# A change to a kernel

A Trainium2 kernel in raw Bass. Each change is traced through the code before it is run; then its result is given, and at the end why.

## The inputs

From the reference program:

~~~python
kernel_name = 'mk_decoder_preln_d1_seqx_r4_77c778'
~~~

The reference program's inputs, by name, type and shape:

~~~text
x: float32 [2, 1024, 256]
ctx_1024: float32 [2, 154, 256]
L0_attn_Wq: float32 [256, 256]
L0_attn_bq: float32 [256]
L0_attn_Wk: float32 [256, 256]
L0_attn_bk: float32 [256]
L0_attn_Wv: float32 [256, 256]
L0_attn_bv: float32 [256]
L0_xattn_g1: float32 [256]
L0_xattn_b1: float32 [256]
L0_xattn_g2: float32 [256]
L0_xattn_b2: float32 [256]
L0_xattn_Wq: float32 [256, 512]
L0_xattn_Wkv: float32 [256, 1024]
L0_xattn_Wout: float32 [512, 256]
L0_xattn_bout: float32 [256]
L0_ffn_Wr: float32 [256, 8]
L0_ffn_br: float32 [8]
L0_ffn_W1: float32 [8, 256, 256]
L0_ffn_b1: float32 [8, 256]
L0_ffn_W2: float32 [8, 256, 256]
L0_ffn_b2: float32 [8, 256]
~~~

## The kernel

This version passes the check below. Parts that the changes do not touch are left out, as marked.

~~~python
from contextlib import ExitStack
import concourse.bass as bass
from concourse import mybir
ALU = mybir.AluOpType
ACT = mybir.ActivationFunctionType
AX = mybir.AxisListType.X
F32 = mybir.dt.float32
F32R = mybir.dt.float32r
BF16 = mybir.dt.bfloat16
I32 = mybir.dt.int32
P = 128
B, S, D = 2, 1024, 256
M = 154
CT = 77
H, DH = 8, 64
E = 8
KB = D // P
TB = S // P
T = B * TB
N = B * S
CAP = N // E
REM = M - P
HG = 4
RK = HG * REM
# ... lines 25 to 27 left out
EPS = 1e-5
# ... lines 29 to 32 left out
def at(off, n):
    return slice(off, off + n) if isinstance(off, int) else bass.ds(off, n)
def batch_of(t):
    return t // TB if isinstance(t, int) else (t >> 3).with_bounds(min_val=0, max_val=B - 1)
def known_zero(t):
    return isinstance(t, int) and t == 0
def build(nc, x, ctx_in, Wq, bq, Wk, bk, Wv, bv, g1, b1, g2, b2, WqX, Wkv, Wout, bout, Wr, br, W1, fb1, W2, fb2, out):
# ... lines 40 to 45 left out
    with ExitStack() as whole:
        def sem(ctx, name):
            return ctx.enter_context(nc.semaphore(name))
# ... lines 49 to 61 left out
        ps = whole.enter_context(nc.psum_tensor("ps", [P, 8, 512], F32))
# ... lines 63 to 73 left out
        (xr,), end = lay(end, [("xr", [P, T * D], F32)])
# ... lines 75 to 78 left out
        xr3 = xr[:].rearrange("p (t c) -> p t c", c=D)
# ... lines 80 to 95 left out
        (kTh, kTl, vTh, vTl, vremh, vreml, woh, wol, wvh, wvl, xh, bvb, init, g2c, cst, cmv, crs, xst, xmv, xnm, xrs, qk), _ = lay(TEMP, [
            ("kTh", [P, 4, B * M], F32R), ("kTl", [P, 4, B * M], F32R), ("vTh", [P, 4, B * M], F32R), ("vTl", [P, 4, B * M], F32R),
            ("vremh", [P, B, 4, RK], F32R), ("vreml", [P, B, 4, RK], F32R),
            ("woh", [P, 4, D], F32R), ("wol", [P, 4, D], F32R),
            ("wvh", [P, KB, D + 2], F32R), ("wvl", [P, KB, D + 2], F32R),
            ("xh", [P, 2, D], F32), ("bvb", [P, D], F32), ("init", [P, REC], F32), ("g2c", [P, 2 * KB], F32),
            ("cst", [CT, 4, 6], F32), ("cmv", [CT, 4, 2], F32), ("crs", [CT, 4], F32),
            ("xst", [P, T, 6], F32), ("xmv", [P, T, 2], F32), ("xnm", [P, T], F32), ("xrs", [P, T], F32), ("qk", [P, 1], F32)])
        with ExitStack() as ph:
# ... lines 105 to 155 left out
            def _(sp):
                wkv_in = Wkv.rearrange("(k p) e -> p k e", p=P)
                sp.dma_start(ctx_n[:], ctx_in.rearrange("b (a p) d -> p (b a) d", p=CT)).then_inc(Q["ctx_ld"], 16)
                sp.dma_start(xr3[:, 0:4, :], X[:, 0:4, :]).then_inc(x_in[0], 16)
                sp.dma_start(wqr[:], Wq.rearrange("(k p) e -> p k e", p=P)).then_inc(Q["wq_ld"], 16)
                sp.dma_start(wkr[:], Wk.rearrange("(k p) e -> p k e", p=P)).then_inc(Q["wk_ld"], 16)
                sp.dma_start(bqb[:], row(bq).broadcast_to([P, D])).then_inc(Q["bias_ld"], 16)
                sp.dma_start(bkb[:], row(bk).broadcast_to([P, D])).then_inc(Q["bias_ld"], 16)
# ... lines 164 to 169 left out
                sp.dma_start(xr3[:, 4:8, :], X[:, 4:8, :]).then_inc(x_in[1], 16)
                sp.dma_start(wo[:], Wout.rearrange("(j p) d -> p j d", p=P)).then_inc(Q["wo_ld"], 16)
                for c in range(2, 4):
                    sp.dma_start(xr3[:, 4 * c:4 * c + 4, :], X[:, 4 * c:4 * c + 4, :]).then_inc(x_in[c], 16)
                sp.dma_start(bvb[:], row(bv).broadcast_to([P, D])).then_inc(Q["bv_ld"], 16)
# ... lines 175 to 179 left out
            def _(pool):
# ... lines 181 to 197 left out
                def split_lo(n):
                    hi, raw, lo = splits[n][1:]
                    pool.wait_ge(Q["split_hi"], n + 1)
                    g.tensor_tensor(lo, raw, hi.bitcast(F32), ALU.subtract).then_inc(Q["split_done"], 1)
                def values_of_rest():
                    pool.wait_ge(Q["rem_zero"], 2)
# ... lines 204 to 215 stand in the diff
                    if t == 2:
                        split_lo(0)
                        split_lo(1)
                    if t == 3:
                        split_lo(2)
                    if t == 4:
                        for z in (vremh, vreml):
                            g.memset(z[:].bitcast(F32), 0.0).then_inc(Q["rem_zero"], 1)
                    if t == 5:
                        split_lo(3)
                        g.memset(init[:], 0.0).then_inc(Q["init_done"], 1)
# ... lines 227 to 243 stand in the diff
                def split_high(n):
                    ld, hi, raw = splits[n][:3]
                    act.wait_ge(Q[ld], 16)
                    a(hi, raw, ACT.Copy).then_inc(Q["split_hi"], 1)
                for q in items:
# ... lines 249 to 253 left out
                    if q == ("kv", 0):
                        split_high(2)
                        act.wait_ge(Q["dots_done"], 5)
                        for k in range(KB):
                            a(wvh[:, k, D:D + 2], wqbk[:, k:k + 1].broadcast_to([P, 2]), ACT.Copy).then_inc(Q["wcol_hi"], 1)
                    if q == ("T", 3):
                        split_high(3)
                    if kind == "T":
                        act.wait_ge(Q["xt_mm"], t + 1)
                        b, o = t // TB, (t % TB) * P
                        dst = xhTh[:].rearrange("p (b k n) -> p b k n", b=B, k=KB)[:, b, :, o:o + P]
                        a(dst, ps[:, t % 2, 0:D].rearrange("p (k n) -> p k n", k=KB), ACT.Copy).then_inc(Q["xt_hi"], 1)
                    elif kind == "V":
                        act.wait_ge(Q["v_mm"], t + 1)
                        a(Vh[:, t * D:(t + 1) * D], ps[:, 2 + t % 2, 0:D], ACT.Copy).then_inc(Q["v_hi"], 1)
                    else:
                        act.wait_ge(Q["unit_mm"], number[q] + 1)
                        if kind == "cn":
                            act.wait_ge(Q["g2_ld"], 32)
                            a(cnf[:, t, :], ps[:, 4 + number[q] % 4, 0:B * M], ACT.Identity, bias=g2c[:, KB + t:KB + t + 1],
                              scale=g2c[:, t:t + 1]).then_inc(Q["cn_aff"], 1)
                            act.wait_ge(Q["cn_aff"], t + 1)
                        src, hi, lo = pieces(q)
                        a(hi, src, ACT.Copy).then_inc(Q["unit_hi"], 1)
            @block.vector
            def _(dve):
                v = nc.vector
                def x_stats(tiles):
                    for t in tiles:
# ... lines 283 to 285 left out
                        v.bn_stats(xst[:, t, :], xr3[:, t, :]).then_inc(Q["xstat"], 1)
                        if t % 4 == 3:
                            for i in range(4 * c, t + 1):
                                dve.wait_ge(Q["xstat"], 4 * c + i + 1)
                                v.bn_aggr(xmv[:, i, :], xst[:, i, :]).then_inc(Q["xstat"], 1)
                            dve.wait_ge(Q["xstat"], 8 * c + 8)
                            v.tensor_scalar(xmv[:, 4 * c:t + 1, 1], xmv[:, 4 * c:t + 1, 1], EPS, None, ALU.add).then_inc(Q["xvar"], 1)
                            v.tensor_scalar(xnm[:, 4 * c:t + 1], xmv[:, 4 * c:t + 1, 0], -1.0, None, ALU.mult).then_inc(Q["xvar"], 1)
                def unit_low(q):
                    dve.wait_ge(Q["unit_hi"], number[q] + 1)
                    src, hi, lo = pieces(q)
                    v.tensor_tensor(lo, src, hi.bitcast(F32), ALU.subtract).then_inc(Q["unit_lo"], 1)
                dve.wait_ge(Q["ctx_ld"], 16)
                for a in range(4):
                    v.bn_stats(cst[:, a, :], ctx_n[:, a, :]).then_inc(Q["cstat"], 1)
                for a in range(4):
                    dve.wait_ge(Q["cstat"], 4 + a)
                    v.bn_aggr(cmv[:, a, :], cst[:, a, :]).then_inc(Q["cstat"], 1)
                dve.wait_ge(Q["cstat"], 8)
                v.tensor_scalar(cmv[:, :, 1], cmv[:, :, 1], EPS, None, ALU.add).then_inc(Q["cvar"], 1)
# ... lines 306 to 309 left out
                for a in range(4):
                    v.tensor_scalar(ctx_n[:, a, :], ctx_n[:, a, :], cmv[:, a, 0:1], crs[:, a:a + 1],
                                    ALU.subtract, ALU.mult).then_inc(Q["cz"], 1)
                dve.wait_ge(Q["bias_ld"], 32)
                for n, (w, bias, to) in enumerate(((wqr[:, 0, :], bkb, wqbk[:, 0:1]), (wqr[:, 1, :], bkb, wqbk[:, 1:2]),
                                                   (wkr[:, 0, :], bqb, cb[:, 0:1]), (wkr[:, 1, :], bqb, cb[:, 1:2]),
                                                   (bqb[:], bkb, qk[:]))):
                    v.tensor_tensor_reduce(prod[:, n, :], w, bias[:], 1.0, 0.0, ALU.mult, ALU.add, to).then_inc(Q["dots_done"], 1)
                dve.wait_ge(Q["dots_done"], 5)
                for q in items:
# ... lines 320 to 322 left out
                    if q == ("kv", 0):
                        dve.wait_ge(Q["wcol_hi"], 2)
                        for k in range(KB):
                            v.tensor_tensor(wvl[:, k, D:D + 2], wqbk[:, k:k + 1].broadcast_to([P, 2]), wvh[:, k, D:D + 2].bitcast(F32),
                                            ALU.subtract).then_inc(Q["wcol_lo"], 1)
# ... lines 328 to 333 left out
                    if kind == "T":
# ... lines 335 to 337 left out
                        v.tensor_tensor(lo, ps[:, t % 2, 0:D].rearrange("p (k n) -> p k n", k=KB), hi.bitcast(F32), ALU.subtract).then_inc(Q["xt_lo"], 1)
                    elif kind == "V":
# ... lines 340 to 342 left out
                        v.tensor_tensor(u[:, t:t + 1], ps[:, 2 + t % 2, D:D + 1], qk[:], ALU.add).then_inc(Q["v_lo"], 1)
# ... lines 344 to 346 left out
            def _(pe):
                def product(o, a, b, first=True, last=True):
                    nc.tensor.matmul(o, a[0], b[0], start=first, stop=False)
                    nc.tensor.matmul(o, a[0], b[1], start=False, stop=False)
                    return nc.tensor.matmul(o, a[1], b[0], start=False, stop=last)
                def unit(q):
# ... lines 353 to 369 left out
                    elif kind == "am":
                        k = q[1]
                        pe.wait_ge(Q["unit_lo"], 2)
                        for e in range(KB):
                            d = slice(k * P, (k + 1) * P)
                            last = product(bank[:, 0:D], (aqh[:, e, d], aql[:, e, d]), (akh[:, e, :], akl[:, e, :]), e == 0, e == KB - 1)
# ... lines 376 to 380 left out
                    elif kind == "kv":
# ... lines 382 to 386 left out
                        w = slice(q[1] * P, (q[1] + 1) * P)
                        for k in range(KB):
                            last = product(bank[:, 0:B * M], (wkvh[:, k, w], wkvl[:, k, w]), (cnTh[:, k, :], cnTl[:, k, :]), k == 0, k == KB - 1)
                    elif kind == "kw":
                        _, k, h = q
                        pe.wait_ge(Q["unit_lo"], number[("kv", 3)] + 1)
                        r, d = slice(64 * (h % 2), 64 * (h % 2) + 64), slice(k * P, (k + 1) * P)
                        last = product(bank[:, 0:B * M], (wqTh[r, h // 2, d], wqTl[r, h // 2, d]), (kTh[r, h // 2, :], kTl[r, h // 2, :]))
                    elif kind == "vw":
                        _, b, j = q
                        pe.wait_ge(Q["unit_lo"], number[("kv", 7)] + 1)
                        pe.wait_ge(Q["split_done"], 4)
                        for n, h in enumerate(VWG[j]):
                            r = slice(64 * (h % 2), 64 * (h % 2) + 64)
                            m = slice(b * M, b * M + P)
# ... lines 402 to 408 stand in the diff
                                               j % 2 == 0, j % 2 == 1)
                    last.then_inc(Q["unit_mm"], 1)
                pe.wait_ge(Q["ident_done"], 2)
                for q in items:
                    t = q[1]
                    if q[0] == "T":
                        pe.wait_ge(Q["xh_done"], t + 1)
                        if t >= 2:
                            pe.wait_ge(Q["xt_lo"], t - 1)
                        for k in range(KB):
                            last = nc.tensor.transpose(ps[:, t % 2, k * P:(k + 1) * P], xh[:, t % 2, k * P:(k + 1) * P], ident[:])
                        last.then_inc(Q["xt_mm"], 1)
                    elif q[0] == "V":
# ... lines 422 to 427 left out
                        for k in range(KB):
                            o = ((t // TB) * KB + k) * S + (t % TB) * P
                            last = product(ps[:, 2 + t % 2, 0:D + 2], (xhTh[:, o:o + P], xhTl[:, o:o + P]), (wvh[:, k, :], wvl[:, k, :]), k == 0, k == KB - 1)
# ... lines 431 to 435 left out
        with ExitStack() as ph:
            (GTh, GTl, Pr, PTh, PTl, P2, P2r, P2Th, P2Tl, x1s, x2s, rec, zn, xnTh, xnTl, z3, z3T, g1b, b1b, boutb, wr, brb, desc, base, sm, racc, oh, idx), _ = lay(TEMP, [
# ... lines 438 to 468 left out
            st3, r3s, v3 = sm[:, 48:54], (sm[:, 54:55], sm[:, 112:113]), sm[:, 55:56]
# ... lines 470 to 503 left out
            def p2t_of(t):
                return (P2Thz, P2Tlz) if isinstance(t, int) and t == T - 1 else (P2Th, P2Tl)
# ... lines 506 to 510 left out
            def bank(i):
                return ps[:, i, :]
            def out_bank(t):
                return bank(6 if isinstance(t, int) and t == T - 1 else 3)
# ... lines 515 to 523 left out
            def live(t):
                return not isinstance(t, int) or 0 <= t < T
            @block.sync
            def _(sp):
                sp.dma_start(g1b[:], row(g1).broadcast_to([P, D])).then_inc(Q["par_ld"], 16)
                sp.dma_start(b1b[:], row(b1).broadcast_to([P, D])).then_inc(Q["par_ld"], 16)
                sp.dma_start(boutb[:], row(bout).broadcast_to([P, D])).then_inc(Q["par_ld"], 16)
                sp.dma_start(wr[:], Wr.rearrange("(k p) e -> p k e", p=P)).then_inc(Q["par_ld"], 16)
                sp.dma_start(brb[:], row(br).broadcast_to([P, E])).then_inc(Q["par_ld"], 16)
                def rows_out(t):
                    sp.wait_ge(Q["rec_x"], t + 1)
                    sp.dma_start(OUT[at(t * P, P), :], rec[:, 0:D]).then_inc(Q["x2_out"], 16)
                with sp.Fori(0, TB) as t:
                    rows_out(t)
                for half in range(2):
                    for n, w in enumerate((W1, W2)):
                        sp.dma_start(W[n, 2, half][:].rearrange("p e (k f) -> p e k f", k=KB),
                                     w[half * (E // 2):(half + 1) * (E // 2)].rearrange("e (k p) f -> p e k f", p=P)).then_inc(w_ld[n, half], 16)
# ... lines 542 to 545 left out
            def _(pe):
                def mm(o, a, b, first=False, last=False):
                    return nc.tensor.matmul(o, a, b, start=first, stop=last)
                def product(o, a, b, first=True, last=True):
                    mm(o, a[0], b[0], first)
                    mm(o, a[0], b[1])
                    return mm(o, a[1], b[0], False, last)
# ... lines 553 to 561 left out
                def p_turn(t):
# ... lines 563 to 567 left out
                    if not isinstance(t, int) or t >= 3:
                        pe.wait_ge(Q["x2_done"], t - 2)
# ... lines 570 to 573 left out
                def p2_turn(t):
# ... lines 575 to 577 left out
                    for n in range(NBLK):
                        if n < H:
                            src, rows = p2_of(t)[0][:, n * M:n * M + P], P
                        else:
                            h = (n - H) * HG
                            src = p2_of(t)[1][:, h:h + HG, :].rearrange("p h m -> p (h m)")
                            rows = RK
# ... lines 585 to 601 left out
                def z3_turn(t):
                    if isinstance(t, int) and t == T - 1:
                        pe.wait_ge(Q["lg_done"], T - 1)
                    pe.wait_ge(Q["z3_done"], t + 1)
# ... lines 606 to 610 left out
                def pv(t):
                    b = batch_of(t)
                    for n in range(TB):
                        if n % 4 == 0:
                            pe.wait_ge(Q["tp_lo"], 2 * t + n // 4 + 1)
                        if n == 0 and (not isinstance(t, int) or t >= 2):
                            pe.wait_ge(Q["t2_lo"], 3 * (t - 1) - 2)
# ... lines 618 to 628 left out
                def scores(t):
                    pe.wait_ge(Q["g_lo"], t + 1)
                    if not isinstance(t, int) or t >= 3:
                        pe.wait_ge(Q["t2_lo"], 3 * (t - 2) if not isinstance(t, int) or t - 2 <= T else 3 * T)
# ... lines 633 to 638 left out
                def count(t, sim_tile):
# ... lines 640 to 642 left out
                    mm(bank(7)[:, 0:E], ones[:], racc[:], False, True).then_inc(Q["cnt_mm"], 1)
                def outp(t, blocks):
                    b = batch_of(t)
                    o_bank = out_bank(t)
                    p2h, p2l = p2t_of(t)
                    for n in blocks:
                        if n == 0:
                            pe.wait_ge(Q["tp_lo"], 2 * T if isinstance(t, int) and t + 3 > T else 2 * (t + 3))
                        if n % 4 == 0:
                            pe.wait_ge(Q["t2_lo"], 3 * t + n // 4 + 1)
                        rows = P if n < H else RK
# ... lines 654 to 657 left out
                    if NBLK - 1 in blocks:
                        last.then_inc(Q["out_mm"], 1)
# ... lines 660 to 720 left out
            def _(act):
# ... lines 722 to 726 left out
                def p2_hi(t):
                    for g in range(3):
                        act.wait_ge(Q["t2_mm"], 3 * t + g + 1)
                        rows, n = (P, 512) if g < 2 else (RK, 256)
                        a(p2t_of(t)[0][0:rows, g * 512:g * 512 + n], bank(g)[0:rows, 0:n], ACT.Copy).then_inc(Q["t2_hi"], 1)
# ... lines 732 to 739 left out
                def record(t):
# ... lines 741 to 743 left out
                    act.wait_ge(Q["mv3_done"], t + 1)
                    a(rec[:, 0:D + 1], x2s[:, 0:D + 1], ACT.Copy).then_inc(Q["rec_x"], 1)
# ... lines 746 to 764 left out
                def weights_hi(s):
                    for share in shares[s]:
                        for i in share:
                            e, n = order[i]
                            act.wait_ge(w_ld[n, e // (E // 2)], 16)
# ... lines 770 to 807 left out
            def _(pool):
                g = nc.gpsimd
                g.memset(racc[:], 0.0).then_inc(Q["const_c"], 1)
                g.iota(q8, pattern=[[1, E]], base=0, channel_multiplier=0, allow_small_or_imprecise_dtypes=True).then_inc(Q["const_c"], 1)
                pool.wait_ge(Q["const_c"], 2)
                g.tensor_scalar(desc[:], q8, -1.0, float(E), ALU.mult, ALU.add).then_inc(Q["const_c"], 1)
                g.tensor_scalar(base[:], q8, float(CAP), 0.0, ALU.mult, ALU.add).then_inc(Q["const_c"], 1)
                last_row = pool.to_reg(N - 1)
                pool.wait_ge(Q["par_ld"], 80)
                def affine(t):
# ... lines 818 to 820 left out
                    g.tensor_tensor(zn[:], zn[:], g1b[:], ALU.mult).then_inc(Q["zg_done"], 1)
                    pool.wait_ge(Q["zg_done"], t + 1)
                    g.tensor_tensor(zn[:], zn[:], b1b[:], ALU.add).then_inc(Q["zn_done"], 1)
                def residual(t):
                    g.tensor_tensor(xr[:, at(t * D, D)], x1s[:], boutb[:], ALU.add).then_inc(Q["xb_done"], 1)
                def norm(t):
# ... lines 827 to 831 left out
                    g.tensor_tensor(p2r[:], p3[:, :, P:M], r3d.broadcast_to([P, H, REM]), ALU.mult).then_inc(Q["p2_done"], 1)
# ... lines 833 to 839 left out
                def rstd3(t):
                    pool.wait_ge(Q["v3_done"], t + 1)
                    g.tensor_tensor(r3_of(t), v3, mhalf[:, 0:1], ALU.pow).then_inc(Q["r3_done"], 1)
                def weights_lo(s):
                    for i in shares[s][0]:
                        pool.wait_ge(w_hi, i + 1)
                        g.tensor_tensor(piece(i, 1), piece(i, 2), piece(i, 0).bitcast(F32), ALU.subtract).then_inc(w_pool, 1)
# ... lines 847 to 875 left out
            def _(dve):
                v = nc.vector
                def p_lo(t):
                    for h in range(2):
                        dve.wait_ge(Q["tp_hi"], 2 * t + h + 1)
# ... lines 881 to 893 stand in the diff
                        h0, h1 = SIMG[g]
                        v.tensor_reduce(mx2[:, h0:h1], bank(5 + g)[:, 0:(h1 - h0) * M].rearrange("p (h m) -> p h m", m=M), AX,
                                        ALU.max).then_inc(Q["max2"], 1)
                        dve.wait_ge(Q["max2"], 3 * t + g + 1)
                        v.tensor_scalar(nb2[:, h0:h1], mx2[:, h0:h1], -P2SC, None, ALU.mult).then_inc(Q["nb2_done"], 1)
# ... lines 899 to 901 left out
                def x1_route1(t, r):
                    if live(t):
                        dve.wait_ge(Q["pv_mm"], t + 1)
                        dve.wait_ge(Q["rs_done"], t + 1)
                        if not known_zero(t):
                            dve.wait_ge(Q["xb_done"], t)
                        v.scalar_tensor_tensor(out=x1s[:], in0=bank(0)[:, 0:D], scalar=rs, in1=xr[:, at(t * D, D)], op0=ALU.mult,
                                               op1=ALU.add).then_inc(Q["x1_done"], 1)
                    if live(r):
                        if known_zero(r):
                            dve.wait_ge(Q["par_ld"], 80)
                        dve.wait_ge(Q["lg_mm"], r + 1)
                        v.tensor_tensor(lg, bank(4)[:, 0:E], brb[:], ALU.add).then_inc(Q["lg_done"], 1)
                    if live(t):
                        dve.wait_ge(Q["x1_done"], t + 1)
                        dve.nop(nofuse=True)
                        v.bn_stats(st1, x1s[:]).then_inc(Q["st1_done"], 1)
# ... lines 919 to 921 left out
                    if live(t):
                        dve.wait_ge(Q["st1_done"], t + 1)
                        dve.nop(nofuse=True)
                        v.bn_aggr(mv1, st1).then_inc(Q["mv1_done"], 1)
                    if live(r):
                        dve.wait_ge(Q["mx3_done"], r + 1)
                        v.tensor_scalar(nmx3, mx3, -1.0, None, ALU.mult).then_inc(Q["nmx3_done"], 1)
                    if live(t):
                        dve.wait_ge(Q["mv1_done"], t + 1)
                        v.tensor_scalar(v1, mv1[:, 1:2], 1.0 + EPS, EPS * EPS, ALU.mult, ALU.add).then_inc(Q["v1_done"], 1)
                def zee(t):
# ... lines 933 to 935 left out
                    v.tensor_scalar(zn[:], x1s[:], mv1[:, 0:1], r1, ALU.subtract, ALU.mult).then_inc(Q["z_done"], 1)
# ... lines 937 to 939 left out
                def route2(t):
                    dve.wait_ge(Q["e8_done"], t + 1)
                    v.scalar_tensor_tensor(out=w8, in0=e8, scalar=1.0, in1=desc[:], op0=ALU.is_ge, op1=ALU.mult).then_inc(Q["w8_done"], 1)
                    dve.wait_ge(Q["rec_x"], t + 1)
                    v.tensor_copy(rec[:, REC - 1:REC].bitcast(I32), tokens[:, at(t, 1)]).then_inc(Q["token_set"], 1)
# ... lines 945 to 951 left out
                    v.tensor_tensor(rec[:, D + 1:D + 2], r3_of(t), gt, ALU.mult).then_inc(Q["rg_done"], 1)
                def smax(t):
# ... lines 954 to 956 left out
                    ut = u[:, at(t, 1)]
                    v.tensor_tensor(sh, mx, ut, ALU.add).then_inc(Q["s_sh"], 1)
                    dve.wait_ge(Q["s_sh"], t + 1)
                    v.tensor_scalar(nb, sh, ut, -PSC, ALU.subtract, ALU.mult).then_inc(Q["s_nb"], 1)
                def place(t):
                    dve.wait_ge(Q["cnt_mm"], t + 1)
                    cnt = bank(7)[:, 0:E]
                    v.tensor_scalar(far, cnt, float(CAP), FAR, ALU.is_ge, ALU.mult).then_inc(Q["far_done"], 1)
                    v.tensor_tensor(pb, cnt, base[:], ALU.add).then_inc(Q["pb_done"], 1)
                    v.tensor_tensor(racc[:], racc[:], oh[:], ALU.add).then_inc(Q["racc_done"], 1)
                    dve.wait_ge(Q["far_done"], t + 1)
                    dve.wait_ge(Q["pb_done"], t + 1)
                    v.tensor_tensor(far, far, pb, ALU.add).then_inc(Q["q1_done"], 1)
                    dve.wait_ge(Q["q1_done"], t + 1)
                    v.tensor_tensor(far, far, oh[:], ALU.mult).then_inc(Q["q2_done"], 1)
                    dve.wait_ge(Q["q2_done"], t + 1)
                    v.tensor_reduce(slot_at, far, AX, ALU.add).then_inc(Q["slot_done"], 1)
                    dve.wait_ge(Q["slot_done"], t + 1)
                    dve.wait_ge(Q["rg_done"], t + 1)
                    dve.wait_ge(Q["racc_done"], t + 1)
                    if not known_zero(t):
                        dve.wait_ge(Q["idx_read"], t)
                    v.tensor_copy(idx[:], slot_at).then_inc(Q["idx_done"], 1)
# ... lines 980 to 1000 stand in the diff
                        last = v.scalar_tensor_tensor(out=GTl[:, k, :], in0=bank(4)[:, k * P:(k + 1) * P], scalar=cb[:, k:k + 1],
                                                      in1=GTh[:, k, :].bitcast(F32), op0=ALU.add, op1=ALU.subtract)
                    last.then_inc(Q["g_lo"], 1)
                def zee3(t):
                    dve.wait_ge(Q["r3_done"], t + 1)
                    v.tensor_scalar(z3[:], x2s[:, 0:D], x2s[:, D:D + 1], r3_of(t), ALU.subtract, ALU.mult).then_inc(Q["z3_done"], 1)
                def weights_lo(s):
                    for i in shares[s][1]:
# ... lines 1009 to 1016 stand in the diff
                        max2(s - 2)
                    if live(s - 4):
                        z3t_copy(s - 4)
                    x1_route1(s - 1, s - 4)
                    if live(s - 2):
# ... lines 1022 to 1024 left out
                    if live(s - 4):
                        route2(s - 4)
                    smax(s)
                    if live(s - 4):
                        place(s - 4)
                    if live(s - 1):
# ... lines 1031 to 1051 stand in the diff
                weights_lo(T)
                max2(T - 1)
# ... lines 1054 to 1068 stand in the diff
                route2(T - 2)
                place(T - 2)
                z3t_copy(T - 1)
                x1_route1(T, T - 1)
                route2(T - 1)
                place(T - 1)
        with ExitStack() as ph:
            things = [("b2r", [P, E * D], F32), ("b1c", [P, E * KB], F32), ("b1rows", [E * KB, P], F32)]
            for j in range(2):
                things += [(f"xg{j}", [P, 2, D], F32), (f"dTh{j}", [P, KB, CAP], F32R), (f"dTl{j}", [P, KB, CAP], F32R),
                           (f"hf{j}", [P, KB, CAP], F32), (f"hTh{j}", [P, KB, CAP], F32R), (f"hTl{j}", [P, KB, CAP], F32R),
                           (f"res{j}", [P, 2, D], F32)]
            (b2r, b1c, b1rows, *by_parity), _ = lay(TEMP, things)
            xg, dTh, dTl, hf, hTh, hTl, res = zip(by_parity[:7], by_parity[7:])
            rec = []
            for half in range(2):
                made, _ = lay(VW_AT + 4 * D * NBLK * (2 * half + 1), [(f"rec{e}", [P, 2, REC], F32) for e in range(4 * half, 4 * half + 4)])
                rec += made
            b1_ld = sem(ph, "b1_ld")
            b2_ld = sem(ph, "b2_ld")
            rec_ld = [sem(ph, f"rec_ld{e}") for e in range(E)]
            token_out = [sem(ph, f"token_out{j}") for j in range(2)]
            names = "b1_mm b1_done xg_done xt_mm dt_hi dt_lo h_mm hf_done ht_hi ht_lo o_mm t_done res_done".split()
            R = {n: sem(ph, "e_" + n) for n in names}
            block = ph.enter_context(nc.Block())
            def steps(slot):
                for s in range(E + 2):
                    slot(s)
            def here(e):
                return 0 <= e < E
# ... lines 1099 to 1101 left out
            def _(sp):
                sp.dma_start(b1rows[:], fb1.rearrange("e (k p) -> (e k) p", p=P)).then_inc(b1_ld, 16)
                for e in range(0, E, 2):
                    sp.dma_start(rec[e][:], slots[e * CAP:(e + 1) * CAP, :].rearrange("(i p) c -> p i c", p=P)).then_inc(rec_ld[e], 16)
                sp.dma_start(b2r[:], fb2.rearrange("(a e) d -> a (e d)", a=1).broadcast_to([P, E * D])).then_inc(b2_ld, 16)
            @block.tensor
            def _(pe):
                def product(o, a, b, first, last):
                    nc.tensor.matmul(o, a[0], b[0], start=first, stop=False)
                    nc.tensor.matmul(o, a[0], b[1], start=False, stop=False)
                    return nc.tensor.matmul(o, a[1], b[0], start=False, stop=last)
                pe.wait_ge(b1_ld, 16)
                nc.tensor.transpose(ps[:, 6, 0:E * KB], b1rows[:], ident[0:E * KB, 0:E * KB]).then_inc(R["b1_mm"], 1)
                def first(e):
                    j = e % 2
                    wh, wl = w_of(0, e)
                    pe.wait_ge(R["dt_lo"], e + 1)
                    if e >= 2:
                        pe.wait_ge(R["hf_done"], e - 1)
                    for f in range(KB):
                        for k in range(KB):
                            c = slice(k * D + f * P, k * D + (f + 1) * P)
                            last = product(ps[:, 2 + j, f * CAP:(f + 1) * CAP], (wh[:, c], wl[:, c]),
                                           (dTh[j][:, k, :], dTl[j][:, k, :]), k == 0, k == KB - 1)
                    last.then_inc(R["h_mm"], 1)
                def turn(e):
                    j = e % 2
                    pe.wait_ge(R["xg_done"], 2 * e + 2)
                    if e >= 2:
                        pe.wait_ge(R["dt_lo"], e - 1)
                    for k in range(KB):
                        for i in range(2):
                            o = k * CAP + i * P
                            last = nc.tensor.transpose(ps[:, j, o:o + P], xg[j][:, i, k * P:(k + 1) * P], ident[:])
                    last.then_inc(R["xt_mm"], 1)
                def second(e):
                    j = e % 2
                    wh, wl = w_of(1, e)
                    pe.wait_ge(R["ht_lo"], e + 1)
                    if e >= 2:
                        pe.wait_ge(R["t_done"], 2 * e - 2)
                    for i in range(2):
                        for f in range(KB):
# ... lines 1145 to 1151 stand in the diff
                    if here(s):
                        turn(s)
                    if here(s - 2):
                        second(s - 2)
                steps(slot)
            @block.scalar
            def _(act):
                a = nc.scalar.activation
                for e in range(1, E, 2):
                    act.dma_start(rec[e][:], slots[e * CAP:(e + 1) * CAP, :].rearrange("(i p) c -> p i c", p=P)).then_inc(rec_ld[e], 16)
                act.wait_ge(R["b1_mm"], 1)
                a(b1c[:], ps[:, 6, 0:E * KB], ACT.Copy).then_inc(R["b1_done"], 1)
                act.wait_ge(R["b1_done"], 1)
                def slot(s):
                    if here(s - 1):
                        e, j = s - 1, (s - 1) % 2
                        act.wait_ge(R["h_mm"], e + 1)
                        for f in range(KB):
                            last = a(hf[j][:, f, :], ps[:, 2 + j, f * CAP:(f + 1) * CAP], ACT.Relu,
                                     bias=b1c[:, e * KB + f:e * KB + f + 1], scale=1.0)
                        last.then_inc(R["hf_done"], 1)
                    if here(s):
                        j = s % 2
                        act.wait_ge(R["xt_mm"], s + 1)
                        a(dTh[j][:], ps[:, j, :].rearrange("p (k c) -> p k c", k=KB), ACT.Copy).then_inc(R["dt_hi"], 1)
                    if here(s - 1):
                        act.wait_ge(R["hf_done"], s)
                        j = (s - 1) % 2
                        a(hTh[j][:], hf[j][:], ACT.Copy).then_inc(R["ht_hi"], 1)
                steps(slot)
            @block.vector
            def _(dve):
                v = nc.vector
# ... lines 1185 to 1192 stand in the diff
                def slot(s):
                    if here(s):
                        j = s % 2
# ... lines 1196 to 1203 stand in the diff
                        v.tensor_tensor(hTl[j][:], hf[j][:], hTh[j][:].bitcast(F32), ALU.subtract).then_inc(R["ht_lo"], 1)
                    if here(s - 2):
                        e, j = s - 2, s % 2
                        if e == 0:
# ... lines 1208 to 1228 stand in the diff
                        g.indirect_dma_start(out=OUT, out_offset=bass.IndirectOffsetOnAxis(ap=tok, axis=0),
                                             in_=res[e % 2][:, i, :], in_offset=None, bounds_check=last_row,
                                             oob_is_err=False).then_inc(token_out[e % 2], 16)
                for j in range(2):
                    pool.wait_ge(token_out[j], 16 * E)
# ... lines 1234 to 1236 left out
def kernel(**inputs):
# ... lines 1238 to 1246 left out
    args.append(nc.dram_tensor("out_rows", (B, S, D), F32, kind="ExternalOutput").ap())
# ... lines 1248 to 1250 left out
~~~

## The check

Each version is built for the chip and then run in the instruction-level simulator with its race detector on. The run must end, and the outputs must be finite and agree with the reference within bounds. A version can fail by a data race, a semaphore race, a deadlock, NaN or inf, wrong values, a read of memory that it has not written, or a refusal by the build. The simulator fills memory that was never written with NaN and refuses most reads of bytes that still belong to an earlier tile.

## Change 1, to the kernel above

~~~diff
--- before.py
+++ after.py
@@ -204,12 +204,18 @@
                     pool.wait_ge(Q["unit_lo"], number[("kv", 7)] + 1)
                     made = 0
                     for src, dst in ((vTh, vremh), (vTl, vreml)):
-                        for h in range(H):
-                            r, c = 64 * (h % 2), REM * (h % HG)
-                            g.tensor_copy(dst[r:r + 64, :, h // 2, c:c + REM],
-                                          src[r:r + 64, h // 2, :].rearrange("p (b m) -> p b m", b=B)[:, :, P:M].bitcast(F32)).then_inc(Q["rem_done"], 1)
+                        for h in range(HG):
+                            r, c = slice(64 * (h % 2), 64 * (h % 2) + 64), REM * h
+                            g.tensor_copy(dst[r, :, h // 2:4:2, c:c + REM],
+                                          src[r, h // 2:4:2, :].rearrange("p j (b m) -> p b j m", b=B)[:, :, :, P:M].bitcast(F32)).then_inc(Q["rem_done"], 1)
                             made += 1
                             pool.wait_ge(Q["rem_done"], made)
+                def add_bv(c):
+                    if c == 0:
+                        pool.wait_ge(Q["bv_ld"], 16)
+                    pool.wait_ge(Q["xh_done"], 4 * c + 4)
+                    xc = xr3[:, 4 * c:4 * c + 4, :]
+                    g.tensor_tensor(xc, xc, bvb[:].rearrange("p (a d) -> p a d", a=1).broadcast_to([P, 4, D]), ALU.add).then_inc(Q["bv_done"], 1)
                 for t in range(T):
                     if t % 4 == 0:
                         rstd(t // 4)
@@ -227,17 +233,14 @@
                         pool.wait_ge(Q["init_done"], 1)
                         g.iota(init[:, REC - 1:REC].bitcast(I32), pattern=[[0, 1]], base=int(FAR), channel_multiplier=0).then_inc(Q["init_done"], 1)
                         g.iota(tokens[:], pattern=[[P, T]], base=0, channel_multiplier=1).then_inc(Q["iota_done"], 1)
-                    if t == 8:
-                        pool.wait_ge(Q["xh_done"], t)
-                        values_of_rest()
+                    if t in (7, 10, 13):
+                        add_bv((t - 7) // 3)
                     if t >= 2:
                         pool.wait_ge(Q["xt_mm"], t - 1)
                     g.tensor_scalar(xh[:, t % 2, :], xr3[:, t, :], xnm[:, t:t + 1], xrs[:, t:t + 1], ALU.add, ALU.mult).then_inc(Q["xh_done"], 1)
-                pool.wait_ge(Q["bv_ld"], 16)
-                for c in range(4):
-                    pool.wait_ge(Q["xh_done"], 4 * c + 4)
-                    xc = xr3[:, 4 * c:4 * c + 4, :]
-                    g.tensor_tensor(xc, xc, bvb[:].rearrange("p (a d) -> p a d", a=1).broadcast_to([P, 4, D]), ALU.add).then_inc(Q["bv_done"], 1)
+                pool.wait_ge(Q["xh_done"], T)
+                values_of_rest()
+                add_bv(3)
             @block.scalar
             def _(act):
                 a = nc.scalar.activation
@@ -402,7 +405,7 @@
                             last = product(bank[:, n * D:(n + 1) * D], (vTh[r, h // 2, m], vTl[r, h // 2, m]), (woh[r, h // 2, :], wol[r, h // 2, :]))
                     else:
                         b = q[1]
-                        pe.wait_ge(Q["rem_done"], 2 * H)
+                        pe.wait_ge(Q["rem_done"], 2 * HG)
                         for g in range(H // HG):
                             for j in (2 * g, 2 * g + 1):
                                 last = product(bank[0:RK, g * D:(g + 1) * D], (vremh[:, b, j, :], vreml[:, b, j, :]), (woh[:, j, :], wol[:, j, :]),
@@ -881,13 +884,34 @@
                         c = slice(h * 512, (h + 1) * 512)
                         v.tensor_tensor(PTl[:, c], bank(3 + h), PTh[:, c].bitcast(F32), ALU.subtract).then_inc(Q["tp_lo"], 1)
                     v.reciprocal(rs, ssum).then_inc(Q["rs_done"], 1)
-                def p2_lo(t):
-                    for g in range(3):
-                        dve.wait_ge(Q["t2_hi"], 3 * t + g + 1)
-                        rows, n = (P, 512) if g < 2 else (RK, 256)
-                        c = slice(g * 512, g * 512 + n)
-                        p2h, p2l = p2t_of(t)
-                        v.tensor_tensor(p2l[0:rows, c], bank(g)[0:rows, 0:n], p2h[0:rows, c].bitcast(F32), ALU.subtract).then_inc(Q["t2_lo"], 1)
+                def x2_p2lo(t, p):
+                    def p2_lo(g):
+                        if live(p):
+                            dve.wait_ge(Q["t2_hi"], 3 * p + g + 1)
+                            rows, n = (P, 512) if g < 2 else (RK, 256)
+                            c = slice(g * 512, g * 512 + n)
+                            p2h, p2l = p2t_of(p)
+                            v.tensor_tensor(p2l[0:rows, c], bank(g)[0:rows, 0:n], p2h[0:rows, c].bitcast(F32), ALU.subtract).then_inc(Q["t2_lo"], 1)
+                    if live(t):
+                        dve.wait_ge(Q["out_mm"], t + 1)
+                        dve.wait_ge(Q["xb_done"], t + 1)
+                        if not known_zero(t):
+                            dve.wait_ge(Q["rec_x"], t)
+                            dve.wait_ge(Q["z3_done"], t)
+                        v.tensor_tensor(x2s[:, 0:D], out_bank(t)[:, 0:D], xr[:, at(t * D, D)], ALU.add).then_inc(Q["x2_done"], 1)
+                        dve.wait_ge(Q["x2_done"], t + 1)
+                        dve.nop(nofuse=True)
+                        v.bn_stats(st3, x2s[:, 0:D]).then_inc(Q["st3_done"], 1)
+                    p2_lo(0)
+                    if live(t):
+                        dve.wait_ge(Q["st3_done"], t + 1)
+                        dve.nop(nofuse=True)
+                        v.bn_aggr(x2s[:, D:D + 2], st3).then_inc(Q["mv3_done"], 1)
+                    p2_lo(1)
+                    if live(t):
+                        dve.wait_ge(Q["mv3_done"], t + 1)
+                        v.tensor_scalar(v3, x2s[:, D + 1:D + 2], EPS, None, ALU.add).then_inc(Q["v3_done"], 1)
+                    p2_lo(2)
                 def max2(t):
                     for g in range(3):
                         dve.wait_ge(Q["sim_mm"], 3 * t + g + 1)
@@ -980,21 +1004,6 @@
                 def xn_lo(t):
                     dve.wait_ge(Q["xn_hi"], t + 1)
                     v.tensor_tensor(xnTl[:], bank(5)[:, 0:D], xnTh[:].bitcast(F32), ALU.subtract).then_inc(Q["xn_lo"], 1)
-                def x2(t):
-                    dve.wait_ge(Q["out_mm"], t + 1)
-                    dve.wait_ge(Q["xb_done"], t + 1)
-                    if not known_zero(t):
-                        dve.wait_ge(Q["rec_x"], t)
-                        dve.wait_ge(Q["z3_done"], t)
-                    v.tensor_tensor(x2s[:, 0:D], out_bank(t)[:, 0:D], xr[:, at(t * D, D)], ALU.add).then_inc(Q["x2_done"], 1)
-                    dve.wait_ge(Q["x2_done"], t + 1)
-                    dve.nop(nofuse=True)
-                    v.bn_stats(st3, x2s[:, 0:D]).then_inc(Q["st3_done"], 1)
-                    dve.wait_ge(Q["st3_done"], t + 1)
-                    dve.nop(nofuse=True)
-                    v.bn_aggr(x2s[:, D:D + 2], st3).then_inc(Q["mv3_done"], 1)
-                    dve.wait_ge(Q["mv3_done"], t + 1)
-                    v.tensor_scalar(v3, x2s[:, D + 1:D + 2], EPS, None, ALU.add).then_inc(Q["v3_done"], 1)
                 def g_lo(t):
                     dve.wait_ge(Q["g_hi"], t + 1)
                     for k in range(KB):
@@ -1009,8 +1018,9 @@
                         dve.wait_ge(w_hi, i + 1)
                         v.tensor_tensor(piece(i, 1), piece(i, 2), piece(i, 0).bitcast(F32), ALU.subtract)
                 def slot(s):
-                    if live(s - 3):
-                        p2_lo(s - 3)
+                    x2_p2lo(s - 4, s - 3)
+                    if live(s - 4):
+                        zee3(s - 4)
                     if live(s - 1):
                         p_lo(s - 1)
                     if live(s - 2):
@@ -1031,21 +1041,19 @@
                         xn_lo(s - 1)
                     if live(s + 1):
                         g_lo(s + 1)
-                    if live(s - 3):
-                        x2(s - 3)
-                        zee3(s - 3)
                 dve.wait_ge(Q["const_c"], 4)
                 g_lo(0)
                 slots_of(dve, slot)
+                x2_p2lo(T - 4, T - 3)
+                zee3(T - 4)
                 p_lo(T - 1)
-                p2_lo(T - 3)
                 max2(T - 2)
                 z3t_copy(T - 4)
                 x1_route1(T - 1, T - 4)
                 recip2(T - 2)
                 zee(T - 1)
                 route2(T - 4)
-                x2(T - 3)
+                x2_p2lo(T - 3, T)
                 xn_lo(T - 1)
                 zee3(T - 3)
                 place(T - 4)
@@ -1054,15 +1062,14 @@
                 z3t_copy(T - 3)
                 x1_route1(T, T - 3)
                 recip2(T - 1)
-                p2_lo(T - 2)
+                x2_p2lo(T, T - 2)
                 route2(T - 3)
                 place(T - 3)
                 weights_lo(T + 1)
-                p2_lo(T - 1)
-                x2(T - 2)
+                x2_p2lo(T - 2, T - 1)
                 zee3(T - 2)
                 weights_lo(T + 2)
-                x2(T - 1)
+                x2_p2lo(T - 1, T)
                 z3t_copy(T - 2)
                 zee3(T - 1)
                 x1_route1(T, T - 2)
@@ -1145,7 +1152,7 @@
                             c, w = slice(i * P, (i + 1) * P), slice(f * D, (f + 1) * D)
                             last = product(ps[:, 4 + j, i * D:(i + 1) * D], (hTh[j][:, f, c], hTl[j][:, f, c]), (wh[:, w], wl[:, w]),
                                            f == 0, f == KB - 1)
-                    last.then_inc(R["o_mm"], 1)
+                        last.then_inc(R["o_mm"], 1)
                 def slot(s):
                     if here(s - 1):
                         first(s - 1)
@@ -1185,8 +1192,6 @@
                 def gated(e):
                     j = e % 2
                     dve.wait_ge(rec_ld[e], 16)
-                    if e >= 2:
-                        dve.wait_ge(R["xt_mm"], e - 1)
                     for i in range(2):
                         r = rec[e][:, i, :]
                         v.tensor_scalar(xg[j][:, i, :], r[:, 0:D], r[:, D:D + 1], r[:, D + 1:D + 2], ALU.subtract, ALU.mult).then_inc(R["xg_done"], 1)
@@ -1196,8 +1201,6 @@
                         dve.wait_ge(R["dt_hi"], s + 1)
                         v.tensor_tensor(dTl[j][:], ps[:, j, :].rearrange("p (k c) -> p k c", k=KB), dTh[j][:].bitcast(F32),
                                         ALU.subtract).then_inc(R["dt_lo"], 1)
-                    if here(s + 1):
-                        gated(s + 1)
                     if here(s - 1):
                         j = (s - 1) % 2
                         dve.wait_ge(R["ht_hi"], s)
@@ -1208,21 +1211,31 @@
                             dve.wait_ge(b2_ld, 16)
                         if e >= 2:
                             dve.wait_ge(token_out[j], 32 * (e // 2))
-                        dve.wait_ge(R["o_mm"], e + 1)
-                        for i in range(2):
-                            v.tensor_tensor(res[j][:, i, :], ps[:, 4 + j, i * D:(i + 1) * D], b2r[:, e * D:(e + 1) * D], ALU.add).then_inc(R["t_done"], 1)
                         for i in range(2):
                             r = rec[e][:, i, :]
+                            dve.wait_ge(R["o_mm"], 2 * e + i + 1)
+                            v.tensor_tensor(res[j][:, i, :], ps[:, 4 + j, i * D:(i + 1) * D], b2r[:, e * D:(e + 1) * D], ALU.add).then_inc(R["t_done"], 1)
                             dve.wait_ge(R["t_done"], 2 * e + i + 1)
                             v.scalar_tensor_tensor(out=res[j][:, i, :], in0=res[j][:, i, :], scalar=r[:, D + 2:D + 3], in1=r[:, 0:D],
                                                    op0=ALU.mult, op1=ALU.add).then_inc(R["res_done"], 1)
                 gated(0)
+                gated(1)
                 steps(slot)
             @block.gpsimd
             def _(pool):
                 g = nc.gpsimd
                 last_row = pool.to_reg(N - 1)
+                def gated(e):
+                    pool.wait_ge(rec_ld[e], 16)
+                    pool.wait_ge(R["xt_mm"], e - 1)
+                    for i in range(2):
+                        r = rec[e][:, i, :]
+                        g.tensor_scalar(xg[e % 2][:, i, :], r[:, 0:D], r[:, D:D + 1], r[:, D + 1:D + 2], ALU.subtract, ALU.mult).then_inc(R["xg_done"], 1)
+                gated(2)
+                gated(3)
                 for e in range(E):
+                    if 4 <= e + 3 < E:
+                        gated(e + 3)
                     for i in range(2):
                         pool.wait_ge(R["res_done"], 2 * e + i + 1)
                         tok = rec[e][:].bitcast(I32)[:, i, REC - 1:REC]
~~~

### Trace

1. Hunks in diff order.
 - Pool `values_of_rest`: 16 copies become 8 with stepped slices; buffers vTh, vTl, vremh, vreml; `rem_done`.
 - Pool x loop: `add_bv(c)` is spread over t = 7, 10, 13 and the end; `values_of_rest` moves behind the loop; buffers xr, bvb; `bv_done`.
 - PE: the `rem_done` wait becomes 2 * HG.
 - DVE: `p2_lo` and `x2` merge into `x2_p2lo(t, p)`; banks 0-2 and 3/6; x2s, st3, v3, P2Tl; the epilogue is reordered.
 - PE `second`: the `o_mm` increment moves into the i loop; bank 4+j.
 - DVE and Pool `gated`: e = 0, 1 stay on DVE and e >= 2 go to Pool; xg, `xg_done`, `xt_mm`.
 - DVE output: one `o_mm` wait per half.

2. `values_of_rest` shapes. For h = 0, `h // 2:4:2` picks j = 0, 2; for h = 3 it picks 1, 3. The old heads h and h+4 share parity and column REM*(h%4), and (h+4)//2 = h//2 + 2, so the same blocks are covered. Both operands are [64, 2, 2, 26], with the partition range taken on dim 0. The count is 2 sources times 4, or 8, which equals `2 * HG`.

3. Does moving `values_of_rest` to the end hang PE? Pool at t = 15 waits `xt_mm` >= 14. If the remainder unit stood before ("T", 13) in `items`, PE would wait on `rem_done` while Pool waited on PE. The order of `items` is left out, so this remains undecided and carries no verdict.

4. `add_bv`. At t = 7 it waits `xh_done` 4, at t = 10 it waits 8, at t = 13 it waits 12, and at the end 16. Each covers the Pool reads of the four xr tiles it rewrites. DVE's `bn_stats` reads precede the chunk's `xvar`, on which the statistics used by xh rest. The `bv_ld` wait runs on the first call, c = 0. The increments still total 4.

5. `x2_p2lo` in the loop. The old order was x2(s-4) and zee3(s-4) at the end of slot s-1, then p2_lo(s-3). The new order starts with the x2 add and puts p2_lo(0) before `bn_aggr`, p2_lo(1) before v3, and zee3 last. For s = 3, live(-1) is false and only p2_lo(0..2) of tile 0 run. For s = 4, t = 0 and `known_zero` skips the two waits. The last loop slot, s = T-1, runs x2(T-5) and p2_lo(T-4).

6. Is P2Tl overwritten under outp(t)? p2_lo(t+1) stands after `dve.wait_ge(Q["out_mm"], t + 1)` in the same call, so that write follows the PE reads. v3 and r3 keep their order, because zee3(t) still waits `r3_done` before the next x2. Bank 3 is freed for p_turn by `x2_done`, which is incremented before any p2_lo wait.

7. Can p2_lo(0) wait on something behind `mv3_done`? If ACT ran record(s-4) before p2_hi(s-3), it would. The ACT, PE and Pool slot bodies are left out. For the epilogue the old order p2_lo(T-1), x2(T-2) shows p2_hi(T-1) cannot sit behind record(T-2). In slot T, pv(T-1) waits `t2_lo` 3(T-3)+1, so p2_turn(T-3) precedes it. For middle trips the printed lines leave the question open.

8. Expert phase, `xg_done`. DVE now runs gated(0) and gated(1), each adding 2. Pool's gated(2) adds 2 to the same semaphore after `pool.wait_ge(rec_ld[e], 16)` and `pool.wait_ge(R["xt_mm"], e - 1)`, that is rec_ld[2] >= 16 and xt_mm >= 1. PE turn(e) waits `R["xg_done"], 2 * e + 2`.

9. By hand: gated(0) brings xg_done to 2, and turn(0) runs and raises xt_mm to 1. turn(1) waits for 4. Is gated(1) ordered before gated(2)? gated(1) waits rec_ld[1], loaded on the ACT queue; rec[2] is loaded on the SP queue. xt_mm >= 1 shows only that turn(0) ran, which needed gated(0) alone. If rec[1] is late, gated(2) raises xg_done from 2 to 4.

10. Then turn(1)'s wait for 4 passes on Pool's two increments while xg[1] is still unwritten. Mixed cases, one increment from each engine, also reach 4. The Trainium skill states that issuing queues share the DMA engines and interleave with no ordering between DMAs, and that engines synchronize only through semaphores. So different increments can meet one wait. No printed line closes this; the added `gated` is shown whole.

11. Later trips: gated(3) waits xt_mm >= 2, so turn(1) has passed its wait. gated(4) at e = 1 waits xt_mm >= 3, and gated(7) at e = 4 waits xt_mm >= 6. From there Pool alone increments, in order. The fault is limited to turn(1). xg reuse is covered: gated(e) waits for turn(e-2) through xt_mm e-1.

12. Does Pool block itself? gated(4) follows the scatters of e = 0, which need second(0) in slot 2. turn(4) comes in slot 4, and nothing before it needs the scatters of e = 1. No cycle appears.

13. `o_mm`. second(0) increments after i = 0 and again after i = 1; DVE waits 2e+1 and 2e+2, and the counts match. But both halves lie in bank 4+j: D = 256 fp32 columns each fill 512. DVE reads columns 0:256 after 2e+1 while PE writes 256:512 of the same bank and partitions. The Trainium skill's PSUM page counts a TensorE write against a VectorE read of one bank and quadrant as a collision, even at disjoint columns. The old single increment after both halves kept them apart, and no new line does. This is a second fault, first possible at second(0) in slot 2.

14. Weighing. The `xg_done` ambiguity is reached at turn(1), in slot 1, before second(0) in slot 2. It exists in the order of the program whatever the DMA timing, and a check for semaphore races should report it. The bank overlap comes later and would be reported as a data race. Hidden slot orders could hang earlier, but no printed line shows it. The forecast is a failure by a semaphore race on `xg_done`, with the bank conflict in bank 4 as the alternative.

Verdict before the run: it fails with a semaphore race (chance of passing: 8 in 100).

### Result

The version failed with a data race.

~~~text
PsumBankConflict: PSUM bank conflict (core 0): DVE READ(ps) and the earlier PE WRITE(ps) both use PSUM bank 4, partitions 0-31, and nothing orders them: the earlier instruction is PE instruction #2333 and engine DVE is only synchronized with PE instructions through #2327.
Prior Instruction I-4024 :  PE Matmult out=[dt.float32@ps_set+2304:[[4096, 128], [1, 256]]] in=[dt.float32r@W2hi0_1201_set+256:[[2048, 128], [1, 256]], dt.float32r@hTl0_3940_set+384:[[512, 128], [1, 128]]] start_tensor_calc=False stop_tensor_calc=True tile_size=(128, 128) tile_position=(0, 0)  update:S[e_o_mm]++1
Current Instruction I-4321 : DVE TensorTensor wait:S[e_o_mm]>=1 out=[dt.float32@res0_3941_set:[[512, 128], [1, 256]]] in=[dt.float32@ps_set+2048:[[4096, 128], [1, 256]], dt.float32@b2r_3932_set:[[2048, 128], [1, 256]]] op=AluOpType.add  update:S[e_t_done]++1
~~~

## Trying a fix

Step 13 found it: I-4024 writes from `ps_set+2304`, the second half of bank 4, while I-4321, released by `e_o_mm>=1`, reads from 2048. Each half needs its own bank. Steps 9 and 10 also hold: Pool's `xg_done` increments must follow gated(1).

~~~diff
--- before.py
+++ after.py
@@ -1151,5 +1151,5 @@
                         for f in range(KB):
                             c, w = slice(i * P, (i + 1) * P), slice(f * D, (f + 1) * D)
-                            last = product(ps[:, 4 + j, i * D:(i + 1) * D], (hTh[j][:, f, c], hTl[j][:, f, c]), (wh[:, w], wl[:, w]),
+                            last = product(ps[:, 4 + j + 2 * i, 0:D], (hTh[j][:, f, c], hTl[j][:, f, c]), (wh[:, w], wl[:, w]),
                                            f == 0, f == KB - 1)
                         last.then_inc(R["o_mm"], 1)
@@ -1215,5 +1215,5 @@
                             r = rec[e][:, i, :]
                             dve.wait_ge(R["o_mm"], 2 * e + i + 1)
-                            v.tensor_tensor(res[j][:, i, :], ps[:, 4 + j, i * D:(i + 1) * D], b2r[:, e * D:(e + 1) * D], ALU.add).then_inc(R["t_done"], 1)
+                            v.tensor_tensor(res[j][:, i, :], ps[:, 4 + j + 2 * i, 0:D], b2r[:, e * D:(e + 1) * D], ALU.add).then_inc(R["t_done"], 1)
                             dve.wait_ge(R["t_done"], 2 * e + i + 1)
                             v.scalar_tensor_tensor(out=res[j][:, i, :], in0=res[j][:, i, :], scalar=r[:, D + 2:D + 3], in1=r[:, 0:D],
@@ -1229,4 +1229,5 @@
                     pool.wait_ge(rec_ld[e], 16)
                     pool.wait_ge(R["xt_mm"], e - 1)
+                    pool.wait_ge(R["xg_done"], 2 * e)
                     for i in range(2):
                         r = rec[e][:, i, :]
~~~

Halves now use banks 4+j and 6+j, so a released read never shares the bank being written; `t_done` still guards reuse. Bank 6 also holds the bias transpose, but ACT reads it before `ht_hi`, on which second(0) rests. Pool's wait for 4 puts gated(2) after gated(1) and closes no cycle, since DVE issues both before its slots. Left-out lines and a fault hidden in the reordered slots remain the risk. Chance of passing: 85 in 100.

The patched version passed the check.

The run confirms the bank split (the patched version was not run on a chip): both hunks at `4 + j + 2 * i` cure the conflict and keep the wait per half. No run tested Pool's added `R["xg_done"], 2 * e` alone, and it is more order than the data need: change 1's run passed `turn(1)` and `gated(2)` before the conflict and named no semaphore race. The first try's "Steps 9 and 10 also hold" is false of step 10: `first(0)` already orders gated(1) before turn(1). The extra wait gives up gated(2) running ahead of gated(1).

## Why change 1 failed

The deciding rule is in the message and the Trainium skill's PSUM page: two engines may not use one bank and quadrant unordered. Before the change, the single increment after both halves kept them apart.

A chip could be harmed when the two accesses overlap (not run): the PSUM page gives TensorE write against VectorE read as a measured `PSUM_COLLISION`, disjoint columns included, mostly with wrong data for the reader.

The trace in hindsight. Step 13 found the fault with the right bank and columns. Steps 10, 11 and 14 put a false one ahead of it, led there by step 9, whose own facts hold. Step 9 asked whether gated(1) is ordered before gated(2), but the question that matters is whether it is ordered before turn(1).

It is. PE's slot 1 runs `first(s - 1)` before `turn(s)`, and first(0) has `pe.wait_ge(R["dt_lo"], e + 1)`. DVE increments `dt_lo` in slot 0, behind `gated(0)` and `gated(1)` on its own strict FIFO queue. So both increments of gated(1) have landed, `xg_done` is at least 4 from DVE alone, and xg[1] is written, whatever Pool adds.

Step 10's "No printed line closes this" looked only inside the added `gated`. Step 11's "The fault is limited to turn(1)" falls with it, and step 14 should have ranked step 13 first.

To carry over. When a completion increment is split so that a reader may start on half of a PSUM result, check that the halves lie in different banks or different 32-partition quadrants, not merely in different columns. Before calling a shared count ambiguous, follow the waiting engine's earlier waits on its own queue.
